# A change to a kernel

A Trainium2 kernel in raw Bass. Each change is traced through the code before it is run; then its result is given, and at the end why.

## The inputs

From the reference program:

~~~python
kernel_name = 'mk_decoder_preln_d1_seqx_r4_754e92'
~~~

The reference program's inputs, by name, type and shape:

~~~text
x: float32 [8, 512, 256]
ctx_1024: float32 [8, 64, 256]
L0_attn_qkv_w: float32 [768, 256]
L0_attn_qkv_b: float32 [768]
L0_attn_proj_w: float32 [256, 256]
L0_attn_proj_b: float32 [256]
L0_ffn_w_router: float32 [8, 256]
L0_ffn_w1_stack: float32 [8, 256, 256]
L0_ffn_w2_stack: float32 [8, 256, 256]
L0_ffn_ws1: float32 [512, 256]
L0_ffn_ws2: float32 [256, 512]
~~~

## The kernel

This version passes the check below. Parts that the changes do not touch are left out, as marked.

~~~python
from contextlib import ExitStack
import concourse.bass as bass
from concourse import mybir
F32 = mybir.dt.float32
BF16 = mybir.dt.bfloat16
F32R = mybir.dt.float32r
I32 = mybir.dt.int32
ALU = mybir.AluOpType
ACT = mybir.ActivationFunctionType
AX = mybir.AxisListType
B, S, D = 8, 512, 256
H, HD = 16, 16
P = 128
TB = S // P
KD = D // P
GH = 4
NG = H // GH
# ... lines 18 to 24 left out
SC = 64
E, F = 8, 256
# ... lines 27 to 31 left out
ROUTE_STEPS = 18
# ... lines 33 to 39 left out
def decoder_layer(nc, x, ctx_n, ctx_t, wqk_t, bqk, wv_t, bv, wp_t, bp, wr_t, w1_t, w2_t, ws1_t,
# ... lines 41 to 45 left out
    with ExitStack() as stack:
        def sem(name):
            return stack.enter_context(nc.semaphore(name))
        bank = [stack.enter_context(nc.psum_tensor(f"bank{i}", [P, 512], F32)) for i in range(8)]
        mid, end = bank[3], bank[7]
# ... lines 51 to 54 left out
        ident = sb("ident", [P, P])
# ... lines 56 to 67 left out
        px = sb("px", [P, TB, SC])
        xm = sb("xm", [P, TB])
# ... lines 70 to 92 left out
        with ExitStack() as phase:
# ... lines 94 to 99 left out
            VO = [sb1(f"VO{i}", [P, TB, H, 32]) for i in range(2)]
            probs = sb1("probs", [P, 2, GH, S])
            qk = sb1("qk", [P, 2, S])
            rest = sb1("rest", [P, 2, S])
            parts = sb1("parts", [P, 3, 4, S], BF16)
# ... lines 105 to 108 left out
            bqks = sb1("bqks", [P, 4])
# ... lines 110 to 119 left out
            pT = sb1("pT", [P, S])
            ctxT = sb1("ctxT", [P, KD, SC])
            ctxN = sb1("ctxN", [SC, D])
# ... lines 123 to 144 left out
        sq_s = sb("sq_s", [P, NFS, HB])
        fin_a = sb("fin_a", [P, B * TB, E])
        fin_b = sb("fin_b", [P, B * TB, E])
        fin_c = sb("fin_c", [P, 2, B * TB])
        tab_t = sb("tab_t", [1, TILES])
        tab_a = sb("tab_a", [1, TILES, E])
        tab_b = sb("tab_b", [1, TILES, E])
        tab_c = sb("tab_c", [1, 2, TILES])
        tab_0 = sb("tab_0", [1, TILES])
        tab_n = sb("tab_n", [1, 2])
        x_in = [sem(f"x_in{i}") for i in range(B)]
        w_in = sem("w_in")
        init = sem("init")
# ... lines 158 to 164 stand in the diff
        mx_ready = sem("mx_ready"); max_done = sem("max_done")
        tm_done = sem("tm_done"); m1_done = sem("m1_done"); m2_done = sem("m2_done")
        mrow_in = [sem(f"mrow_in{i}") for i in range(2)]
        s_ready = sem("s_ready"); exp_done = sem("exp_done"); pv_done = sem("pv_done")
        o_done = sem("o_done"); turn_done = sem("turn_done"); rden_done = sem("rden_done")
        on_done = sem("on_done"); ont_done = sem("ont_done"); oT_done = sem("oT_done"); pj_done = sem("pj_done"); x1_done = sem("x1_done")
        tri_set = sem("tri_set"); half_set = sem("half_set"); zeros_set = sem("zeros_set")
        var_done = sem("var_done")
        ctx_in = sem("ctx_in")
        f_bn = sem("f_bn"); f_mv = sem("f_mv"); f_var = sem("f_var"); f_rstd = sem("f_rstd")
        f_norm = sem("f_norm"); f_tr = sem("f_tr"); f_T = sem("f_T")
        lg_done = sem("lg_done"); xm_done = sem("xm_done"); px_done = sem("px_done")
        xr_done = sem("xr_done"); pt_done = sem("pt_done"); pT_done = sem("pT_done")
# ... lines 178 to 205 left out
        def apart(eng):
            eng.nop(nofuse=True)
# ... lines 208 to 213 left out
        def finish(steps):
            for _ in steps:
# ... lines 216 to 218 left out
        def _(sp):
# ... lines 220 to 222 left out
            for dst, src in (
                (ident[:], ident_d),
                (wqk[:], wqk_t), (bqks[:], bqk),
# ... lines 226 to 234 left out
            def scratch_out(a, par, c):
                sp.wait_ge(q3_done, 4 * a + c + 1)
                apart(sp)
                if c == 0 and not (isinstance(a, int) and a < 2):
                    sp.wait_ge(stack_in, 16 * 2 * NS * (a - 1))
                apart(sp)
                sp.dma_start(scratch[par, :, c].rearrange("n p s -> p n s"), parts[:, :, c, :]
                             ).then_inc(scr_out, 16)
            def stack_load(a, par):
                sp.wait_ge(scr_out, 64 * (a + 1))
                apart(sp)
                if not (isinstance(a, int) and a < 2):
                    sp.wait_ge(s_ready, 64 * (a - 1))
                apart(sp)
# ... lines 249 to 254 left out
            def max_rows(a, par, g):
                sp.wait_ge(m2_done, NG * a + g + 1)
                apart(sp)
# ... lines 258 to 260 left out
            def context_load(a):
                if not (isinstance(a, int) and a == 0):
                    sp.wait_ge(lg_done, a)
                    apart(sp)
                    sp.wait_ge(xpv_done, 2 * a)
                    apart(sp)
# ... lines 267 to 270 left out
            def turned_store(a):
                sp.wait_ge(f_T, KD * (2 * a + 2))
                apart(sp)
                sp.dma_start(x_turned[bass.ds(a, 1)].rearrange("o p k s -> p (o k) s"), xrT[:]
                             ).then_inc(turned_out, 16)
            def batch(b, par):
                prv2, prv, nxt, nxt2 = flags(b)
# ... lines 278 to 280 left out
                if prv2:
                    turned_store(b - 2)
                if prv:
# ... lines 284 to 286 left out
                if nxt2:
# ... lines 288 to 317 left out
            def tile_load(t, i, u):
                if not (isinstance(t, int) and t < RING):
                    sp.wait_ge(tx_done, t - RING + 1)
                    apart(sp)
# ... lines 322 to 324 left out
            def tile_store(t, i, u):
                sp.wait_ge(yt_done, t + 1)
                apart(sp)
# ... lines 328 to 338 left out
            def block_out(b):
                sp.wait_ge(add2_done, TB * (b + 1))
                apart(sp)
                sp.dma_start(out[bass.ds(b, 1)].rearrange("o (t p) d -> p (o t) d", p=P),
                             tile(b, 0, TB)).then_inc(out_done, 16)
            def half_load(b, h):
                if not (isinstance(b, int) and b == 0):
                    sp.wait_ge(xsl_done, 2 * b + h - 1)
                    apart(sp)
# ... lines 348 to 358 left out
        def _(pe):
            def misc_free(prev):
                if prev:
                    pe.wait_ge(prev[0], prev[1])
            def transposes(a, k, prev):
                pe.wait_ge(norm_done, TB * (a + 1))
                misc_free(prev)
                for t in range(TB):
                    mm = pe.transpose(mid[:, t * P:(t + 1) * P], xn[0][:, t, k * P:(k + 1) * P],
                                      ident[:])
                mm.then_inc(tr_done, 1)
                return xnT_done, KD * a + k + 1
            def project_qk(a, c, prev):
                pe.wait_ge(xnT_done, KD * (a + 1))
                misc_free(prev)
                for k in range(KD):
# ... lines 375 to 381 stand in the diff
                    for k in range(KD):
                        mm = pe.matmul(mid[:, t * D:(t + 1) * D],
                                       xnT[0][:, k, (2 * i + t) * P:(2 * i + t + 1) * P],
                                       wv[:, k, :], start=(k == 0), stop=(k == KD - 1))
                mm.then_inc(vmm_done, 1)
                return v_done, 4 * a + 2 * i + 2
            def max_scores(a, par, m):
                if m == 0:
                    pe.wait_ge(stack_in, 16 * 2 * NS * (a + 1))
                for q in range(TB):
                    n = 4 * m + q
                    if not (isinstance(a, int) and a == 0 and n < 2):
                        pe.wait_ge(max_done, 64 * a + n - 1)
# ... lines 395 to 398 left out
            def turn_max(a, g, prev):
                pe.wait_ge(max_done, 64 * a + 16 * (g + 1))
                misc_free(prev)
                pe.transpose(end[0:GH * TB, 0:P], mneg[:, g % 2, :], ident[:]
                             ).then_inc(tm_done, 1)
                return m2_done, NG * a + g + 1
            def turn_sums(b, g, prev):
                pe.wait_ge(o_done, NG * b + g + 1)
                misc_free(prev)
                for t in range(TB):
                    mm = pe.transpose(end[:, t * P:(t + 1) * P], o_sb[:, t * P:(t + 1) * P],
                                      ident[:])
                mm.then_inc(turn_done, 1)
                return on_done, NG * b + g + 1
            def turn_heads(b, k, prev):
                pe.wait_ge(on_done, NG * (b + 1))
                misc_free(prev)
                for t in range(TB):
                    mm = pe.transpose(end[:, t * P:(t + 1) * P],
                                      o_nat[:, t, k * P:(k + 1) * P], ident[:])
                mm.then_inc(ont_done, 1)
                return oT_done, KD * b + k + 1
            def project_out(b, i, prev):
                pe.wait_ge(oT_done, KD * (b + 1))
                misc_free(prev)
                for t in range(2):
                    for k in range(KD):
                        mm = pe.matmul(end[:, t * D:(t + 1) * D],
                                       oT[:, k, (2 * i + t) * P:(2 * i + t + 1) * P],
                                       wp[:, k, :], start=(k == 0), stop=(k == KD - 1))
                mm.then_inc(pj_done, 1)
# ... lines 430 to 441 left out
            def values(b, par, s):
# ... lines 443 to 448 left out
                for j in range(GH):
                    mm = pe.matmul(bank[6][32 * j:32 * j + 32, :], VO[par][:, kb, g * GH + j, :],
                                   probs[:, kb % 2, j, :], start=(kb == 0), stop=(kb == TB - 1))
                mm.then_inc(pv_done, 1)
            def front_transposes(a, r, k, prev):
                pe.wait_ge(f_norm, TB * (2 * a + r + 1))
                misc_free(prev)
                for t in range(TB):
                    mm = pe.transpose((end, mid)[r][:, t * P:(t + 1) * P],
                                      xn[1 + r][:, t, k * P:(k + 1) * P], ident[:])
                mm.then_inc(f_tr, 1)
                return f_T, KD * (2 * a + r) + k + 1
            def context_logits(a, prev):
                pe.wait_ge(f_T, KD * (2 * a + 1))
                pe.wait_ge(ctx_in, 32 * (a + 1))
# ... lines 464 to 470 stand in the diff
                return px_done, TB * (a + 1)
            def turn_probs(a, prev):
                pe.wait_ge(px_done, TB * (a + 1))
# ... lines 474 to 480 stand in the diff
                pe.wait_ge(pT_done, a + 1)
                misc_free(prev)
                for t in (2 * i, 2 * i + 1):
                    mm = pe.matmul((mid, end)[i][:, t % 2 * D:(t % 2 + 1) * D],
                                   pT[0:SC, t * P:(t + 1) * P], ctxN[:],
                                   start=True, stop=True)
                mm.then_inc(xpv_done, 1)
                return x2_done, TB * a + 2 * i + 2
            def router(a, prev):
                pe.wait_ge(f_T, KD * (2 * a + 2))
                misc_free(prev)
                for t in range(TB):
                    for k in range(KD):
                        mm = pe.matmul(mid[:, t * E:(t + 1) * E],
                                       xrT[:, k, t * P:(t + 1) * P], wr[:, k, :],
                                       start=(k == 0), stop=(k == KD - 1))
                mm.then_inc(rt_mm, 1)
                return rt_d, a + 1
            def count_rows(a, prev):
                pe.wait_ge(oh_done, a + 1)
                misc_free(prev)
                for t in range(TB + 1):
                    dst = end[:, t * E:(t + 1) * E]
                    for v in range(min(t, TB - 1) + 1):
                        mm = pe.matmul(dst, tri[:, 0 if v == t else 1, :], oh[:, v, :],
                                       start=(v == 0), stop=(v == min(t, TB - 1)))
                mm.then_inc(rk_mm, 1)
                return rk_step, 2 * (a + 1)
            def batch(b, par):
                prv2, prv, nxt, nxt2 = flags(b)
                in_mid, in_end = last
                if prv2:
                    in_mid = x2_done, TB * (b - 2) + 2
                    in_end = x2_done, TB * (b - 1)
                for s in range(SLOTS):
                    if s % 4 == 0:
                        b = own_copy(pe, b)
                    m = s + AHEAD
                    ahead = iter(())
                    if m < SLOTS:
                        ahead = max_scores(b, par, m)
                    elif nxt:
                        ahead = max_scores(b + 1, 1 - par, m - SLOTS)
                    for j in range(GH):
                        scores(b, par, s, j)
                        next(ahead, None)
                        if j == 1:
                            if s > 0:
# ... lines 529 to 534 stand in the diff
                            if prv2 and s == 4:
                                in_mid = router(b - 2, in_mid)
                            if nxt and s in (5, 6):
                                in_mid = project_v(b + 1, s - 5, in_mid)
                            if nxt2 and s in (7, 8):
# ... lines 540 to 545 stand in the diff
                        g = s // 4 + 1
                        if g < NG:
                            in_end = turn_max(b, g, in_end)
                        elif nxt:
                            in_end = turn_max(b + 1, 0, in_end)
                    if s % 4 == 2:
                        if s > 2:
                            in_end = turn_sums(b, s // 4 - 1, in_end)
                        elif prv:
                            in_end = turn_sums(b - 1, NG - 1, in_end)
                    if prv and s in (3, 4):
# ... lines 557 to 570 stand in the diff
            pe.wait_ge(w_in, 16 * 10)
            in_mid = in_end = None
            for a in range(2):
                for k in range(KD):
                    in_mid = transposes(a, k, in_mid)
                for c in range(4):
                    in_mid = project_qk(a, c, in_mid)
                if a == 0:
                    for i in range(2):
                        in_mid = project_v(0, i, in_mid)
            for m in range(AHEAD):
                for _ in max_scores(0, 0, m):
                    pass
                if m == 4:
                    in_end = turn_max(0, 0, in_end)
            last = in_mid, in_end
            last = batch(0, 0)
            last = batch(1, 1)
            with pe.Fori(0, 2) as i:
                for u in range(2):
                    batch(2 * i + 2 + u, u)
            batch(6, 0)
            in_mid, in_end = batch(7, 1)
            values(B - 1, 1, SLOTS - 1)
            in_end = turn_sums(B - 1, NG - 1, in_end)
            for k in range(KD):
                in_mid = front_transposes(B - 2, 1, k, in_mid)
            for k in range(KD):
                in_end = turn_heads(B - 1, k, in_end)
            in_mid = router(B - 2, in_mid)
            for i in range(2):
# ... lines 602 to 609 stand in the diff
            for k in range(KD):
                in_mid = front_transposes(B - 1, 1, k, in_mid)
            in_mid = router(B - 1, in_mid)
            in_end = count_rows(B - 1, in_end)
            misc_free(in_mid)
            misc_free(in_end)
            def three_passes(dst, pairs):
                n = 0
                for a, b in pairs:
                    for i, j in ((0, 0), (0, 1), (1, 0)):
                        mm = pe.matmul(dst, a[i], b[j], start=(n == 0),
                                       stop=(n == 3 * len(pairs) - 1))
                        n += 1
                return mm
            def tile_turn(t, i, u):
# ... lines 625 to 627 left out
                for k in range(KD):
                    mm = pe.transpose(bank[u % 2][:, k * P:(k + 1) * P],
                                      xt[:, u % RING, k * P:(k + 1) * P], ident[:])
                mm.then_inc(tx_done, 1)
# ... lines 632 to 645 left out
            def tile_turn_hidden(t, u):
# ... lines 647 to 649 left out
                for k in range(F // P):
                    mm = pe.transpose(bank[4 + u % 2][:, k * P:(k + 1) * P],
                                      sq_t[:, u % 2, k * P:(k + 1) * P], ident[:])
                mm.then_inc(th_done, 1)
# ... lines 654 to 698 left out
            def shared_down(b, h):
# ... lines 700 to 702 left out
                for t in range(2):
                    mm = three_passes(bank[4 + h][:, t * D:(t + 1) * D], [
                        ([hs[i][:, h, c, t * P:(t + 1) * P] for i in range(2)],
                         [ws2[i][:, c, :] for i in range(2)]) for c in range(NFS)])
                mm.then_inc(down_done, 1)
# ... lines 708 to 718 left out
                shared_down(b, 0)
            shared_block(1)
            with pe.Fori(2, B) as b:
                shared_block(b)
            shared_down(B - 1, 1)
        @block.scalar
        def _(act):
            def copy_xT(a, k):
                act.wait_ge(tr_done, KD * a + k + 1)
                if not (isinstance(a, int) and a == 0):
                    act.wait_ge(vmm_done, 2 * a)
                act.activation(xnT[0][:, k, :], mid[:], ACT.Copy).then_inc(xnT_done, 1)
            def copy_qk(a, c):
# ... lines 732 to 745 stand in the diff
                if not (isinstance(b, int) and b == 0 and g == 0):
                    act.wait_ge(turn_done, NG * b + g)
                act.activation(o_sb[:], bank[6][:], ACT.Copy).then_inc(o_done, 1)
            def copy_oT(b, k):
                act.wait_ge(ont_done, KD * b + k + 1)
                if not (isinstance(b, int) and b == 0):
                    act.wait_ge(pj_done, 2 * b)
                act.activation(oT[:, k, :], end[:], ACT.Copy).then_inc(oT_done, 1)
            def copy_front(a, r, k):
                act.wait_ge(f_tr, KD * (2 * a + r) + k + 1)
                if r == 0:
                    if not (isinstance(a, int) and a == 0):
                        act.wait_ge(lg_done, a)
                    dst = xnT[1]
                else:
                    if not (isinstance(a, int) and a == 0):
                        act.wait_ge(rt_mm, a)
                        act.wait_ge(turned_out, 16 * a)
                    dst = xrT
                act.activation(dst[:, k, :], (end, mid)[r][:], ACT.Copy).then_inc(f_T, 1)
            def context_probs(a):
                act.wait_ge(xm_done, 2 * a + 2)
                if not (isinstance(a, int) and a == 0):
# ... lines 769 to 782 stand in the diff
                    act.wait_ge(rt_step, ROUTE_STEPS * a)
                act.activation(rt["e"][:], rt["d"][:], ACT.Exp).then_inc(rt_e, 1)
            def batch(b, par):
                prv2, prv, nxt, nxt2 = flags(b)
                for s in range(SLOTS):
                    u = SLOTS * b + s
                    for j in range(GH):
                        act.wait_ge(s_ready, 64 * b + 4 * s + j + 1)
                        if j == 0 and not (isinstance(b, int) and b == 0 and s < 2):
# ... lines 792 to 807 stand in the diff
                        elif prv:
                            copy_o(b - 1, NG - 1)
                    if prv and s in (3, 4):
                        copy_oT(b - 1, s - 3)
                    if prv and s in (11, 12):
                        copy_front(b - 1, 0, s - 11)
                    if prv and s == 13:
                        context_probs(b - 1)
                    if prv and s == 14:
                        copy_probs(b - 1)
            act.wait_ge(w_in, 16 * 10)
            for a in range(2):
                for k in range(KD):
                    copy_xT(a, k)
                for c in range(5):
                    if c < 4:
                        copy_qk(a, c)
                    if c > 0:
                        second_part(a, c - 1)
# ... lines 827 to 838 left out
            router_exp(B - 2)
# ... lines 840 to 845 left out
            for i in range(4):
                act.activation(w1[0][:, 2 * i:2 * i + 2], w1raw[:, 2 * i:2 * i + 2], ACT.Copy
# ... lines 848 to 852 left out
            for i in range(2):
                act.activation(w2[0][:, 2 * i:2 * i + 2], w2raw[:, 2 * i:2 * i + 2], ACT.Copy
                               ).then_inc(w2_hi, 1)
            router_exp(B - 1)
            for i in range(2, 4):
                act.activation(w2[0][:, 2 * i:2 * i + 2], w2raw[:, 2 * i:2 * i + 2], ACT.Copy
                               ).then_inc(w2_hi, 1)
            def tile_hi(t, u):
# ... lines 861 to 863 left out
                act.activation(xT2[0][:, u % 2].rearrange("p k s -> p (k s)"),
                               bank[u % 2][:, 0:D], ACT.Copy).then_inc(xth_done, 1)
# ... lines 866 to 871 left out
            def tile_hidden_hi(t, u):
# ... lines 873 to 875 left out
                act.activation(hT2[0][:, u % 2].rearrange("p k s -> p (k s)"),
                               bank[4 + u % 2][:, 0:F], ACT.Copy).then_inc(hth_done, 1)
            def tile_result(t, i, u):
# ... lines 879 to 881 left out
                act.activation(yt[:, u % RING, :], bank[6 + u % 2][:, 0:D], ACT.Copy
# ... lines 883 to 903 left out
            def shared_hi(b, h):
# ... lines 905 to 907 left out
                act.activation(xs2[0][:, h].rearrange("p k s -> p (k s)"),
                               xs3[:, h].rearrange("p k s -> p (k s)"), ACT.Copy
# ... lines 910 to 918 left out
            def shared_hidden_hi(b, h):
# ... lines 920 to 922 left out
                for c in range(NFS):
                    act.wait_ge(sqs_done, n + c + 1)
                    act.activation(hs[0][:, h, c, :], sq_s[:, c, :], ACT.Copy
# ... lines 926 to 928 left out
            act.activation(ws1[0][:].rearrange("p k f -> p (k f)"), wsraw[:, 0, :], ACT.Copy
                           ).then_inc(ws_hi, 1)
            act.activation(ws2[0][:].rearrange("p k f -> p (k f)"), wsraw[:, 1, :], ACT.Copy
# ... lines 932 to 949 left out
        def _(dve):
            def stats(a, first):
# ... lines 952 to 955 left out
                apart(dve)
# ... lines 957 to 962 left out
                apart(dve)
                for t in range(TB):
                    dve.bn_aggr(mv[0][:, t, :], st[0][:, t, :]).then_inc(mv_done, 1)
                yield
                dve.wait_ge(mv_done, TB * (a + 1))
                if not (isinstance(a, int) and a == 0):
                    dve.wait_ge(rstd_done, a)
                dve.tensor_scalar(var[0][:], mv[0][:, :, 1], EPS, None, ALU.add).then_inc(var_done, 1)
            def norm(a):
                dve.wait_ge(rstd_done, a + 1)
                if not (isinstance(a, int) and a == 0):
                    dve.wait_ge(tr_done, KD * a)
                for t in range(TB):
                    dve.tensor_scalar(xn[0][:, t, :], tile(a, t)[:, 0], mv[0][:, t, 0:1],
# ... lines 977 to 982 stand in the diff
                    dve.wait_ge(pv_done, SLOTS * (a - 1))
                for t in range(2):
                    dve.tensor_tensor(
                        VO[par][:, 2 * i + t, :, 1:1 + HD],
                        mid[:, t * D:(t + 1) * D].rearrange("p (h d) -> p h d", d=HD),
                        bvs[:].rearrange("p (h d) -> p h d", d=HD), ALU.add
                    ).then_inc(v_done, 1)
            def maxima(a, m):
                g = m // GH
                for q in range(TB):
                    n = 4 * m + q
                    dve.wait_ge(mx_ready, 64 * a + n + 1)
# ... lines 995 to 1000 left out
            def split_max(a, g):
# ... lines 1002 to 1005 left out
                dve.tensor_copy(mparts[:, g % 2, 0, :], end[0:GH * TB, 0:P]
                                ).then_inc(m1_done, 1)
                dve.wait_ge(m1_done, G + 1)
                dve.tensor_tensor(mparts[:, g % 2, 1, :], end[0:GH * TB, 0:P],
                                  mparts[:, g % 2, 0, :], ALU.subtract).then_inc(m2_done, 1)
            def normalise(b, g):
# ... lines 1012 to 1015 left out
                sums = end[:].rearrange("p (t j c) -> p t j c", t=TB, j=GH)
# ... lines 1017 to 1026 left out
            def add_out(b, i):
# ... lines 1028 to 1030 left out
                dve.tensor_tensor(t, end[:].rearrange("p (t d) -> p t d", t=2), t, ALU.add
                                  ).then_inc(x1_done, 1)
            def row_stats(a, r):
# ... lines 1034 to 1041 left out
                apart(dve)
# ... lines 1043 to 1046 left out
                apart(dve)
# ... lines 1048 to 1055 left out
            def row_norm(a, r):
                n = 2 * a + r
                dve.wait_ge(f_rstd, n + 1)
                if not (isinstance(a, int) and a == 0 and r == 0):
                    dve.wait_ge(f_tr, KD * n)
                if r == 1 and not (isinstance(a, int) and a == 0):
                    dve.wait_ge(rows_out, 16 * 2 * TB * a)
                for t in range(TB):
                    dve.tensor_scalar(xn[1 + r][:, t, :], tile(a, t)[:, 0], mv[1][:, t, 0:1],
                                      rstd[1][:, t:t + 1], ALU.subtract, ALU.mult
                                      ).then_inc(f_norm, 1)
                    yield
            def context_max(a):
# ... lines 1069 to 1075 stand in the diff
                                  ).then_inc(xm_done, 1)
            def context_invert(a):
                dve.wait_ge(px_done, TB * (a + 1))
                if not (isinstance(a, int) and a == 0):
                    dve.wait_ge(x2_done, TB * a)
                dve.reciprocal(xr[:], xsum[:]).then_inc(xr_done, 1)
            def context_add(a, i):
                dve.wait_ge(xr_done, a + 1)
                dve.wait_ge(xpv_done, 2 * a + i + 1)
                for t in (2 * i, 2 * i + 1):
                    xt_ = tile(a, t)[:, 0]
                    dve.scalar_tensor_tensor(
                        out=xt_, in0=(mid, end)[i][:, t % 2 * D:(t % 2 + 1) * D],
# ... lines 1089 to 1103 left out
            def router_logits(a):
                step, _, _ = chain(rt_step, ROUTE_STEPS * a)
                dve.wait_ge(rt_mm, a + 1)
                logits = mid[:, 0:TB * E].rearrange("p (t e) -> p t e", e=E)
# ... lines 1108 to 1112 left out
            def route(a):
                _, put, done = chain(rt_step, ROUTE_STEPS * a + 1)
# ... lines 1115 to 1160 left out
            def count_on(a):
                dve.wait_ge(rk_mm, a + 1)
                if not (isinstance(a, int) and a == 0):
                    dve.wait_ge(rk_step, 2 * a)
                    dve.wait_ge(rows_done, a)
                count = end[:, 0:TB * E].rearrange("p (t e) -> p t e", e=E)
                dve.tensor_tensor(rt["row"][:], count,
                                  next_row[:].unsqueeze(1).to_broadcast([P, TB, E]), ALU.add
                                  ).then_inc(rk_step, 1)
                dve.wait_ge(rk_step, 2 * a + 1)
                dve.tensor_tensor(next_row[:], end[:, TB * E:(TB + 1) * E], next_row[:],
                                  ALU.add).then_inc(rk_step, 1)
            def send_rows(a):
                dve.wait_ge(rk_step, 2 * (a + 1))
                _, put, done = chain(pos_step, 4 * a)
                for i in range(2):
# ... lines 1177 to 1180 left out
                    apart(dve)
# ... lines 1182 to 1187 left out
                apart(dve)
                dve.tensor_copy(rows_i[:], place[:, :, bass.ds(a * TB, TB)]
                                ).then_inc(rows_done, 1)
            def batch(b, par):
                prv2, prv, nxt, nxt2 = flags(b)
                routing = iter(())
                for s in range(SLOTS):
                    if s % 4 == 0:
                        b = own_copy(dve, b)
                    between = iter(())
                    start = 0
                    if prv2 and s == 0:
                        between = row_stats(b - 2, 1)
                    if prv2 and s == 1:
                        between, start = row_norm(b - 2, 1), 1
# ... lines 1203 to 1212 stand in the diff
                    if prv and s == 10:
                        between, start = row_norm(b - 1, 0), 1
                    if prv2 and s == 11:
                        between = send_rows(b - 2)
                    m = s + AHEAD
                    ahead = range(TB)
                    if m < SLOTS:
                        ahead = maxima(b, m)
# ... lines 1221 to 1232 stand in the diff
                    if prv2 and s == 4:
                        router_logits(b - 2)
                    if s % 4 == 1:
                        if s // 4 + 1 < NG:
                            split_max(b, s // 4 + 1)
                        elif nxt:
                            split_max(b + 1, 0)
                    if s % 4 == 2:
                        if s > 2:
                            normalise(b, s // 4 - 1)
                        elif prv:
# ... lines 1244 to 1251 stand in the diff
                        context_invert(b - 1)
                    if prv and s == 15:
                        for i in range(2):
                            context_add(b - 1, i)
            for i in range(2):
                dve.memset(KS[i][KS_ROWS:KM_ROWS], 1.0).then_inc(init, 1)
            for i in range(2):
                dve.memset(VO[i][:], 0.0).then_inc(init, 1)
            dve.wait_ge(init, 4)
            for i in range(2):
                dve.memset(VO[i][:, :, :, 0:1], 1.0).then_inc(init, 1)
            dve.memset(zeros[:], 0.0).then_inc(zeros_set, 1)
            for a in range(2):
                finish(stats(a, True))
                finish(norm(a))
            dve.wait_ge(w_in, 16 * 10)
            dve.wait_ge(init, 6)
# ... lines 1269 to 1276 stand in the diff
                finish(maxima(0, m))
                if m == 4:
                    split_max(0, 0)
            batch(0, 0)
            batch(1, 1)
            with dve.Fori(0, 2) as i:
                for u in range(2):
                    batch(2 * i + 2 + u, u)
            batch(6, 0)
            batch(7, 1)
            finish(row_stats(B - 2, 1))
            normalise(B - 1, NG - 1)
            finish(row_norm(B - 2, 1))
# ... lines 1290 to 1294 left out
            finish(route(B - 2))
# ... lines 1296 to 1300 left out
            count_on(B - 2)
# ... lines 1302 to 1313 left out
            finish(route(B - 1))
            count_on(B - 1)
            finish(send_rows(B - 1))
            step, _, _ = chain(fin_step, 0)
# ... lines 1318 to 1441 left out
            def next_results(b):
                for t in range(TB):
                    dve.wait_ge(got_in[t], 32 * b)
                apart(dve)
# ... lines 1446 to 1476 left out
                experts_add(B - 1, h)
        @block.gpsimd
        def _(pool):
            def inverse_std(a):
                pool.wait_ge(var_done, a + 1)
                if not (isinstance(a, int) and a == 0):
                    pool.wait_ge(norm_done, TB * a)
                pool.tensor_tensor(rstd[0][:], var[0][:], minus_half[:], ALU.pow
                                   ).then_inc(rstd_done, 1)
            def add_bias(a):
                pool.wait_ge(norm_done, TB * (a + 1))
                apart(pool)
                for t in range(TB):
# ... lines 1490 to 1496 stand in the diff
                pool.tensor_tensor(rest[:, c % 2, :], qk[:, c % 2, :], parts[:, 0, c, :],
                                   ALU.subtract).then_inc(r1_done, 1)
            def third_part(a, c):
                pool.wait_ge(q2_done, 4 * a + c + 1)
                pool.tensor_tensor(parts[:, 2, c, :], rest[:, c % 2, :], parts[:, 1, c, :],
                                   ALU.subtract).then_inc(q3_done, 1)
            def row_inverse_std(a, r):
                n = 2 * a + r
                pool.wait_ge(f_var, n + 1)
                if not (isinstance(a, int) and a == 0 and r == 0):
                    pool.wait_ge(f_norm, TB * n)
                pool.tensor_tensor(rstd[1][:], var[1][:], minus_half[:], ALU.pow
                                   ).then_inc(f_rstd, 1)
            def scatter_rows(a):
                pool.wait_ge(rows_done, a + 1)
                apart(pool)
                for i in range(2):
                    for t in range(TB):
                        pool.indirect_dma_start(
                            x_rows, bass.IndirectOffsetOnAxis(ap=rows_i[:, i, t:t + 1], axis=0),
                            xn[2][:, t, :], None).then_inc(rows_out, 16)
            def batch(b, par):
                prv2, prv, nxt, nxt2 = flags(b)
                for s in range(SLOTS):
                    if prv2 and s == 0:
                        row_inverse_std(b - 2, 1)
                    if nxt2 and s == 2:
                        inverse_std(b + 2)
                    if nxt2 and s == 4:
# ... lines 1526 to 1535 stand in the diff
            pool.wait_ge(half_set, 1)
            pool.wait_ge(w_in, 16 * 10)
            inverse_std(0)
            add_bias(0)
            for c in range(5):
                if c < 4:
                    first_rest(0, c)
                if c > 0:
                    third_part(0, c - 1)
            inverse_std(1)
            add_bias(1)
            for c in range(5):
                if c < 4:
                    first_rest(1, c)
                if c > 0:
                    third_part(1, c - 1)
            batch(0, 0)
            batch(1, 1)
            with pool.Fori(0, 2) as i:
                for u in range(2):
                    batch(2 * i + 2 + u, u)
            batch(6, 0)
            batch(7, 1)
            row_inverse_std(B - 2, 1)
            row_inverse_std(B - 1, 0)
            scatter_rows(B - 2)
            row_inverse_std(B - 1, 1)
            scatter_rows(B - 1)
            pool.wait_ge(zero_done, 1)
            pool.wait_ge(zeros_set, 1)
            for e in range(E):
                pool.indirect_dma_start(
                    x_rows, bass.IndirectOffsetOnAxis(ap=zero_i[:, e:e + 1], axis=0), zeros[:],
                    None).then_inc(zero_out, 16)
            def fetch_results(b):
                pool.wait_ge(now_done, b + 1)
                apart(pool)
                for t in range(TB):
                    if not (isinstance(b, int) and b == 0):
                        pool.wait_ge(add2_done, TB * (b - 1) + t + 1)
                        apart(pool)
# ... lines 1577 to 1586 left out
def kernel(x, ctx_1024, L0_attn_qkv_w, L0_attn_qkv_b, L0_attn_proj_w, L0_attn_proj_b,
# ... lines 1588 to 1608 left out
    ins = {
# ... lines 1610 to 1617 left out
        "ident": np.eye(P, dtype=np.float32), "tri": tri, "const": const,
# ... lines 1619 to 1627 left out
~~~

## The check

Each version is built for the chip and then run in the instruction-level simulator with its race detector on. The run must end, and the outputs must be finite and agree with the reference within bounds. A version can fail by a data race, a semaphore race, a deadlock, NaN or inf, wrong values, a read of memory that it has not written, or a refusal by the build. The simulator fills memory that was never written with NaN and refuses most reads of bytes that still belong to an earlier tile.

## Change 1, to the kernel above

~~~diff
--- before.py
+++ after.py
@@ -158,7 +158,7 @@
         bn_done = sem("bn_done"); mv_done = sem("mv_done")
         rstd_done = sem("rstd_done"); norm_done = sem("norm_done"); xb_done = sem("xb_done")
         tr_done = sem("tr_done"); xnT_done = sem("xnT_done")
-        qkmm_done = sem("qkmm_done"); qk_done = sem("qk_done")
+        qkmm_done = sem("qkmm_done"); qk_done = sem("qk_done"); q1_done = sem("q1_done")
         r1_done = sem("r1_done"); q2_done = sem("q2_done"); q3_done = sem("q3_done")
         scr_out = sem("scr_out"); stack_in = sem("stack_in")
         vmm_done = sem("vmm_done"); v_done = sem("v_done")
@@ -375,7 +375,7 @@
                     mm = pe.matmul(mid[:], wqk[:, k, c * P:(c + 1) * P], xnT[0][:, k, :],
                                    start=(k == 0), stop=(k == KD - 1))
                 mm.then_inc(qkmm_done, 1)
-                return qk_done, 8 * a + 2 * c + 2
+                return qk_done, 4 * a + c + 1
             def project_v(a, i, prev):
                 misc_free(prev)
                 for t in range(2):
@@ -464,7 +464,7 @@
                 misc_free(prev)
                 for t in range(TB):
                     for k in range(KD):
-                        mm = pe.matmul(end[:, t * SC:(t + 1) * SC],
+                        mm = pe.matmul(mid[:, t * SC:(t + 1) * SC],
                                        xnT[1][:, k, t * P:(t + 1) * P], ctxT[:, k, :],
                                        start=(k == 0), stop=(k == KD - 1))
                 mm.then_inc(lg_done, 1)
@@ -474,7 +474,7 @@
                 misc_free(prev)
                 apart(pe)
                 for t in range(TB):
-                    mm = pe.transpose(end[0:SC, t * P:(t + 1) * P], px[:, t, :], ident[:])
+                    mm = pe.transpose(mid[0:SC, t * P:(t + 1) * P], px[:, t, :], ident[:])
                 mm.then_inc(pt_done, 1)
                 return pT_done, a + 1
             def context_values(a, i, prev):
@@ -529,6 +529,8 @@
                                 values(b, par, s - 1)
                             elif prv:
                                 values(b - 1, 1 - par, SLOTS - 1)
+                            if prv2 and s == 10:
+                                in_end = count_rows(b - 2, in_end)
                         if j == 2:
                             if prv2 and s in (2, 3):
                                 in_mid = front_transposes(b - 2, 1, s - 2, in_mid)
@@ -540,6 +542,10 @@
                                 in_mid = transposes(b + 2, s - 7, in_mid)
                             if nxt2 and 9 <= s < 13:
                                 in_mid = project_qk(b + 2, s - 9, in_mid)
+                            if prv and s == 13:
+                                in_mid = context_logits(b - 1, in_mid)
+                            if prv and s == 14:
+                                in_mid = turn_probs(b - 1, in_mid)
                             if prv and s == 15:
                                 in_mid = context_values(b - 1, 0, in_mid)
                     if s % 4 == 1:
@@ -557,14 +563,8 @@
                         in_end = turn_heads(b - 1, s - 3, in_end)
                     if prv and s in (7, 8):
                         in_end = project_out(b - 1, s - 7, in_end)
-                    if prv2 and s == 9:
-                        in_end = count_rows(b - 2, in_end)
                     if prv and s in (11, 12):
                         in_end = front_transposes(b - 1, 0, s - 11, in_end)
-                    if prv and s == 13:
-                        in_end = context_logits(b - 1, in_end)
-                    if prv and s == 14:
-                        in_end = turn_probs(b - 1, in_end)
                     if prv and s == 15:
                         in_end = context_values(b - 1, 1, in_end)
                 return in_mid, in_end
@@ -602,8 +602,8 @@
                 in_end = project_out(B - 1, i, in_end)
             for k in range(KD):
                 in_end = front_transposes(B - 1, 0, k, in_end)
-            in_end = context_logits(B - 1, in_end)
-            in_end = turn_probs(B - 1, in_end)
+            in_mid = context_logits(B - 1, in_mid)
+            in_mid = turn_probs(B - 1, in_mid)
             in_mid = context_values(B - 1, 0, in_mid)
             in_end = context_values(B - 1, 1, in_end)
             in_end = count_rows(B - 2, in_end)
@@ -732,14 +732,12 @@
                 act.wait_ge(qkmm_done, 4 * a + c + 1)
                 if not (isinstance(a, int) and a == 0 and c < 2):
                     act.wait_ge(r1_done, 4 * a + c - 1)
-                if not (isinstance(a, int) and a == 0):
-                    act.wait_ge(scr_out, 64 * a)
                 act.activation(qk[:, c % 2, :], mid[:], ACT.Identity, bias=bqks[:, c:c + 1]
-                               ).then_inc(qk_done, 1)
-                act.activation(parts[:, 0, c, :], mid[:], ACT.Identity, bias=bqks[:, c:c + 1]
                                ).then_inc(qk_done, 1)
             def second_part(a, c):
                 act.wait_ge(r1_done, 4 * a + c + 1)
+                if not (isinstance(a, int) and a == 0):
+                    act.wait_ge(scr_out, 64 * a)
                 act.activation(parts[:, 1, c, :], rest[:, c % 2, :], ACT.Copy).then_inc(q2_done, 1)
             def copy_o(b, g):
                 act.wait_ge(pv_done, SLOTS * b + TB * (g + 1))
@@ -769,14 +767,14 @@
                     act.wait_ge(pt_done, a)
                     act.wait_ge(xr_done, a)
                 for t in range(TB):
-                    act.activation(px[:, t, :], end[:, t * SC:(t + 1) * SC], ACT.Exp,
+                    act.activation(px[:, t, :], mid[:, t * SC:(t + 1) * SC], ACT.Exp,
                                    bias=xb[:, t:t + 1], scale=D ** -0.5,
                                    accum_out=xsum[:, t:t + 1]).then_inc(px_done, 1)
             def copy_probs(a):
                 act.wait_ge(pt_done, a + 1)
                 if not (isinstance(a, int) and a == 0):
                     act.wait_ge(xpv_done, 2 * a)
-                act.activation(pT[0:SC, :], end[0:SC, :], ACT.Copy).then_inc(pT_done, 1)
+                act.activation(pT[0:SC, :], mid[0:SC, :], ACT.Copy).then_inc(pT_done, 1)
             def router_exp(a):
                 act.wait_ge(rt_d, a + 1)
                 if not (isinstance(a, int) and a == 0):
@@ -792,16 +790,16 @@
                             act.wait_ge(pv_done, u - 1)
                         act.activation(probs[:, s % 2, j, :], bank[(GH * s + j) % NSB][:], ACT.Exp,
                                        scale=HD ** -0.5).then_inc(exp_done, 1)
+                        if prv2 and s == 5 and j == 1:
+                            router_exp(b - 2)
                     if prv2 and s in (2, 3):
                         copy_front(b - 2, 1, s - 2)
-                    if prv2 and s == 4:
-                        router_exp(b - 2)
                     if nxt2 and s in (7, 8):
                         copy_xT(b + 2, s - 7)
                     if nxt2 and 9 <= s < 13:
                         copy_qk(b + 2, s - 9)
-                    if nxt2 and 10 <= s < 14:
-                        second_part(b + 2, s - 10)
+                    if nxt2 and 11 <= s < 15:
+                        second_part(b + 2, s - 11)
                     if s % 4 == 0:
                         if s > 0:
                             copy_o(b, s // 4 - 1)
@@ -977,6 +975,12 @@
                                       rstd[0][:, t:t + 1], ALU.subtract, ALU.mult
                                       ).then_inc(norm_done, 1)
                     yield
+            def first_part(a, c):
+                dve.wait_ge(qk_done, 4 * a + c + 1)
+                if not (isinstance(a, int) and a == 0):
+                    dve.wait_ge(scr_out, 64 * a)
+                apart(dve)
+                dve.tensor_copy(parts[:, 0, c, :], qk[:, c % 2, :]).then_inc(q1_done, 1)
             def copy_v(a, par, i):
                 dve.wait_ge(vmm_done, 2 * a + i + 1)
                 if i == 0 and not (isinstance(a, int) and a < 2):
@@ -1069,7 +1073,7 @@
                 dve.wait_ge(lg_done, a + 1)
                 if not (isinstance(a, int) and a == 0):
                     dve.wait_ge(px_done, TB * a)
-                dve.tensor_reduce(xm[:], end[:, 0:TB * SC].rearrange("p (t s) -> p t s", s=SC),
+                dve.tensor_reduce(xm[:], mid[:, 0:TB * SC].rearrange("p (t s) -> p t s", s=SC),
                                   AX.X, ALU.max).then_inc(xm_done, 1)
                 dve.wait_ge(xm_done, 2 * a + 1)
                 dve.tensor_scalar(xb[:], xm[:], -(D ** -0.5), None, ALU.mult
@@ -1203,10 +1207,10 @@
                     if nxt2 and s == 2:
                         between = stats(b + 2, False)
                     if nxt2 and s == 3:
-                        between, start = norm(b + 2), 1
+                        between, start = norm(b + 2), 2
                     if prv2 and s == 5:
-                        routing = route(b - 2)
-                    if s in (5, 6, 7):
+                        routing, start = route(b - 2), 2
+                    if s in (5, 6, 7, 8):
                         between = routing
                     if prv and s == 9:
                         between = row_stats(b - 1, 0)
@@ -1221,12 +1225,15 @@
                     elif nxt:
                         ahead = maxima(b + 1, m - SLOTS)
                     for q in ahead:
+                        if nxt2 and 10 <= s < 14 and q == 0:
+                            first_part(b + 2, s - 10)
                         if q >= start:
                             next(between, None)
-                    if s in (5, 6):
-                        for _ in range(3):
-                            next(between, None)
-                    else:
+                        if prv2 and s == 10 and q == 2:
+                            count_on(b - 2)
+                    if s in (6, 7):
+                        next(between, None)
+                    elif s != 5:
                         finish(between)
                     if nxt and s in (5, 6):
                         copy_v(b + 1, 1 - par, s - 5)
@@ -1244,8 +1251,6 @@
                             normalise(b - 1, NG - 1)
                     if prv and s in (7, 8):
                         add_out(b - 1, s - 7)
-                    if prv2 and s == 9:
-                        count_on(b - 2)
                     if prv and s == 13:
                         context_max(b - 1)
                     if prv and s == 14:
@@ -1269,8 +1274,12 @@
             dve.tensor_copy(tri[:], tri_f[:]).then_inc(tri_set, 1)
             dve.tensor_copy(next_row[:], first).then_inc(tri_set, 1)
             dve.wait_ge(tri_set, 2)
-            for i in range(2):
-                copy_v(0, 0, i)
+            for a in range(2):
+                for c in range(4):
+                    first_part(a, c)
+                if a == 0:
+                    for i in range(2):
+                        copy_v(0, 0, i)
             for b in range(2, B):
                 dve.wait_ge(x_in[b], 16)
             for m in range(AHEAD):
@@ -1490,7 +1499,7 @@
                     xt = tile(a, t)[:, 0]
                     pool.tensor_tensor(xt, xt, bps[:], ALU.add).then_inc(xb_done, 1)
             def first_rest(a, c):
-                pool.wait_ge(qk_done, 8 * a + 2 * c + 2)
+                pool.wait_ge(q1_done, 4 * a + c + 1)
                 if not (isinstance(a, int) and a == 0 and c < 2):
                     pool.wait_ge(q3_done, 4 * a + c - 1)
                     pool.wait_ge(q2_done, 4 * a + c - 1)
@@ -1526,10 +1535,10 @@
                         add_bias(b + 2)
                     if prv and s == 9:
                         row_inverse_std(b - 1, 0)
-                    if nxt2 and 9 <= s < 13:
-                        first_rest(b + 2, s - 9)
                     if nxt2 and 10 <= s < 14:
-                        third_part(b + 2, s - 10)
+                        first_rest(b + 2, s - 10)
+                    if nxt2 and 11 <= s < 15:
+                        third_part(b + 2, s - 11)
                     if prv2 and s == 14:
                         scatter_rows(b - 2)
             pool.memset(minus_half[:], -0.5).then_inc(half_set, 1)
~~~

### Trace

1. Hunks in the diff's order.
   - New semaphore `q1_done`.
   - `project_qk` now releases `mid` at `qk_done` 4a+c+1.
   - `context_logits` and `turn_probs` move from `end` (bank 7) to `mid` (bank 3).
   - `count_rows` moves to s=10, j=1. The context calls join the `mid` chain at s=13 and 14, and in the tail too.
   - ACT: `copy_qk` loses its second activation (into `parts[:,0,c]`) and its `scr_out` wait. `second_part` gains that wait and runs at s=11..14.
   - ACT: `context_probs` and `copy_probs` read `mid`. `router_exp` moves to s=5, j=1.
   - DVE: new `first_part` (qk to `parts[:,0,c]`, increments `q1_done`). `context_max` reads `mid`.
   - DVE: the starts of `norm` and `route` change, `route` spreads over s=5..8, and `count_on` moves to s=10, q=2.
   - DVE prologue: `first_part` for a=0 and a=1 is placed around `copy_v`.
   - Pool: `first_rest` waits `q1_done` 4a+c+1 and runs at s=10..13. `third_part` runs at s=11..14.

2. `qk_done` counting. `copy_qk` now has one increment per (a,c), so c=0 of a=0 gives 1 and c=3 of a=1 gives 8. `project_qk` returns 4a+c+1, which is 1 and 8. The only other waiter is `first_part`, also at 4a+c+1. The numbers agree.

3. Is `parts[:,0,c]` safe against the DMA of a-1? `first_part` waits `scr_out` 64*a, and `scratch_out` gives 4 × 16 = 64 per a. No DMA of a can add to that count early, because each one needs `q3_done` of a, which comes after `q1_done` of a. `second_part` keeps the same guard for `parts[:,1,c]`. Both writers are covered.

4. Could `qk[:, c%2]` be overwritten while DVE reads it? `copy_qk` at c waits `r1_done` 4a+c-1, meaning `first_rest` of c-2 is complete. That one waited `q1_done` of c-2. For a=0, c=2 it waits 1, which is `first_rest(0,0)`. The chain ACT, DVE, Pool, ACT orders the reuse. `tensor_copy` from SBUF fp32 to SBUF bf16 is an ordinary VectorE copy, so the operands are legal.

5. The `mid` chain in a middle batch, b=3.
   - s=2,3 run `front_transposes(1,1)`, s=4 `router`, s=5,6 `project_v`, s=7,8 `transposes`, and s=9..12 `project_qk(5,c)`, the last returning `qk_done` 24.
   - s=13 `context_logits(2)` waits that 24. s=14 waits `px_done` 12, s=15 waits `pT_done` 3.
   - The next batch restarts from `x2_done` TB*(b-2)+2. Each PE write to `mid` waits for the last reader of it.

   The `end` chain at s=8, 10, 11 reads `x1_done`, then `count_rows`, then `rk_step`, which is also consistent.

6. `count_on` at s=10. PE issues `count_rows` at j=1 after `oh_done` b-1. `route` is finished on DVE at s=8, where `elif s != 5` reaches `finish(between)`. DVE then waits `rk_mm` after its q=2 step. PE needs nothing later from DVE for j=1, so no cycle arises here. `send_rows` at s=11 finds `rk_step` already issued.

7. `router_exp` at s=5, j=1 waits `rt_d`, fed by `router_logits` at s=4 on DVE. `route` starts drawing at q≥2 of s=5, by which time ACT needs only `s_ready` for j=0 and j=1. This order has no loop on the printed lines.

8. Steady-state split for a=b+2. `copy_qk` c is at s=9+c, `first_part` and `first_rest` at s=10+c, `second_part` and `third_part` at s=11+c. `copy_qk` c=2 at s=11 needs `r1_done` of c=0 from s=10. `first_rest` c=2 at s=12 needs q2 and q3 of c=0 from s=11. All point backward. The order of SP's calls inside its batch is left out.

9. Prologue: the wait that moved from ACT to DVE. Before, Pool's `first_rest(0,0)` waited only on `qk_done` from ACT. Now it reads `pool.wait_ge(q1_done, 4 * a + c + 1)`, which is `q1_done` ≥ 1. Only `first_part` increments `q1_done`, so where does DVE issue its first `first_part`?
   DVE's order is `for a in range(2): finish(stats(a, True)); finish(norm(a))`, then the `w_in` and `init` waits, then the `tri` copies, and only then `first_part(0, 0)`.

10. What does DVE need before that point? For a=0, `norm(0)` waits `rstd_done` 1, given by Pool's `inverse_std(0)`, its first call. That passes. For a=1, `stats(1)` ends with `rstd_done` ≥ 1, also met, then increments `var_done` to 2. `norm(1)` begins with `dve.wait_ge(rstd_done, a + 1)`, that is, 2.

11. Who gives `rstd_done` its second increment? Only `inverse_std(1)`; `row_inverse_std` increments `f_rstd`. Pool's prologue order is `inverse_std(0)`, `add_bias(0)`, then the loop over c with `first_rest(0, c)` and `third_part(0, c - 1)`, and only afterwards `inverse_std(1)`. No hunk alters that block. The Pool sequencer stands at its wait for `q1_done` ≥ 1 while the value is 0.

12. Closing the loop.
    - DVE waits for `rstd_done` 2, which Pool issues after `first_rest(0,0)`.
    - Pool waits for `q1_done` 1, which DVE issues after `norm(1)`.

    `finish` drains a generator where it stands, so nothing of `first_part` is hoisted. The generator's waits are emitted in line, and raw code has no scheduler to move them. Could ACT or PE break it? PE does `transposes(0)` and `project_qk(0,0)` and `(0,1)`, and ACT raises `qk_done` to 2. Then `copy_qk(0,2)` needs `r1_done` 1 from Pool, so ACT stalls as well. None of these engines increments `q1_done` or `rstd_done`.

13. Remaining tail, briefly. `context_logits(B-1)` now waits `rt_d` 7 from `router(B-2)`, which PE issued earlier. The DVE and ACT lines between are partly left out, but the run does not reach them.

14. Weighing. The slot moves and bank moves hold on the printed lines. The prologue cycle between DVE's `norm(1)` and Pool's `first_rest(0,0)` does not depend on timing and is met near the start of the kernel, before any batch. The forecast is that DVE, Pool, ACT and PE stop waiting on one another and the run does not end.

Verdict before the run: it deadlocks (chance of passing: 3 in 100).

### Result

The version deadlocked.

~~~text
DeadlockException: Deadlock detected!
simulate(): machine quiescent with 44 timeline(s) still parked — deadlock:
  core 0 I-11911: parked on SemWait { wait: SyncWait { sync_type: semaphore, id: 119, ant_name: Some("q1_done"), wait_mode: sem_ge_imm, wait_value: Some(1), wait_reg: None }, receive_overhead_ns: 35 }
  core 0 I-6019: parked on SemWait { wait: SyncWait { sync_type: semaphore, id: 120, ant_name: Some("r1_done"), wait_mode: sem_ge_imm, wait_value: Some(1), wait_reg: None }, receive_overhead_ns: 8 }
  core 0 I-71: parked on SemWait { wait: SyncWait { sync_type: semaphore, id: 122, ant_name: Some("q3_done"), wait_mode: sem_ge_imm, wait_value: Some(1), wait_reg: None }, receive_overhead_ns: 0 }
  core 0 I-814: parked on SemWait { wait: SyncWait { sync_type: semaphore, id: 118, ant_name: Some("qk_done"), wait_mode: sem_ge_imm, wait_value: Some(3), wait_reg: None }, receive_overhead_ns: 29 }
[cut]
~~~

## Trying a fix

Steps 9 to 12: I-11911 is Pool's `q1_done` ≥ 1, I-6019 ACT's `r1_done` ≥ 1, I-814 likely PE's `qk_done` ≥ 3, I-71 SP's `q3_done` ≥ 1; the rest is cut. `inverse_std(1)` must precede Pool's first `q1_done` wait; moving it keeps DVE's order.

~~~diff
--- before.py
+++ after.py
@@ -1547,4 +1547,5 @@
             inverse_std(0)
             add_bias(0)
+            inverse_std(1)
             for c in range(5):
                 if c < 4:
@@ -1552,5 +1553,4 @@
                 if c > 0:
                     third_part(0, c - 1)
-            inverse_std(1)
             add_bias(1)
             for c in range(5):
~~~

`inverse_std(1)` needs only `var_done` 2 and `norm_done` 4, which DVE gives before `norm(1)`. DVE then reaches `first_part(0, 0)`, and Pool, ACT and PE follow; `copy_v` frees `mid` for `transposes(1)`. `rstd[0]` stays guarded by `norm_done`, and the counts do not change. The risk is a second fault in the batches or the tail that this stall hid, above all in SP's left-out order. The printed chains there hold, so a pass is likelier than not. Chance of passing: 82 in 100.

The patched version passed the check.

The run confirms that the early `inverse_std(1)` removes the cycle; the patched version was not run on a chip. The patch cures the fault. It keeps every slot and bank move, and gives up no overlap, since DVE runs `norm(1)` before any `first_part`. "must precede" is too strong: DVE could instead issue `first_part(0, c)` before `norm(1)`. Change 1 moves no call of SP, and its slot and bank moves were not tested alone, so none is proven singly.

## Why change 1 failed

The rule comes from the code: each engine meets its waits in its own program order, so a wait placed ahead of an increment delays that increment too. In the passing kernel `first_rest(0, c)` waited on `qk_done`, which ACT raises for a=0 without `norm(1)`. The Trainium skill's Architecture page gives each engine its own instruction stream, synchronized only through semaphores, so a chip would hang too; not run.

The trace in hindsight. Steps 9 to 12 decided it, with the true cycle.

Step 12 is inexact: "`copy_qk(0,2)` needs `r1_done` 1 from Pool, so ACT stalls". ACT meets `second_part(0, 0)` first, also at `r1_done` 1. PE also gets through `project_qk(0, 2)`, whose wait is `qk_done` 2, and parks at 3.

Step 7 is false in "ACT needs only `s_ready`": at j=0 it also waits `pv_done` u-1. Its claim that `router_logits` feeds `rt_d` rests on left-out lines, and so does step 5's `x1_done` return of `project_out`. Step 5 also gives the `end` chain wrongly: `turn_max(b, 3)` at s=9 takes `project_out`'s return, so `count_rows` at s=10 waits `m2_done`; `turn_sums(b, 1)` later at s=10 waits `rk_step`, and `front_transposes` at s=11 waits `on_done`.

The patched version's pass supports the slot and `mid` moves of steps 5 to 8, and the tail of step 13, in the simulator only.

To carry over. When a wait is moved to a semaphore raised by a different engine, follow that engine's program up to the increment that meets the wait, and check that nothing it waits for on the way depends, directly or through another engine, on what the waiting engine issues after the new wait.
